# A change to a kernel

A Trainium2 kernel in Tile for eight cores. Each change is traced through the code before it is run; then its result is given, and at the end why.

## The reference

~~~python
import numpy as np
import jax
import jax.numpy as jnp
def _softmax(x, axis=-1):
    return jax.nn.softmax(x, axis=axis)
def _gelu(x):
    return jax.nn.gelu(x, approximate=True)
def _silu(x):
    return jax.nn.silu(x)
def _sigmoid(x):
    return jax.nn.sigmoid(x)
def _layernorm(x, axis=-1, eps=1e-05):
    m = jnp.mean(x, axis=axis, keepdims=True)
    v = jnp.var(x, axis=axis, keepdims=True)
    return (x - m) / jnp.sqrt(v + eps)
def _scatter_add(tgt, idx, src, axis=0):
    return tgt.at[idx].add(src)
def _segment_sum(src, seg, n):
    return jax.ops.segment_sum(src, seg, n)
kernel_name = 'mk_hybrid_d1_jaxref_r4_5aaeb0'
def setup_float32(seed: int=0):
    np.random.seed(seed)
    _w = jnp.asarray
    def _L0_attn_a_setup():
        import math
        import jax, jax.numpy as jnp
        import numpy as np
        N_HEADS = 16
        D_EMBED = 256
        key = jax.random.key(0)
        ks = jax.random.split(key, 5)
        b, l, d = (2, 512, D_EMBED)
        return {'x': jax.random.normal(ks[0], (b, l, d), dtype=jnp.float32), 'w_in': jax.random.normal(ks[1], (3 * d, d), dtype=jnp.float32) * 0.02, 'b_in': jax.random.normal(ks[2], (3 * d,), dtype=jnp.float32) * 0.02, 'w_out': jax.random.normal(ks[3], (d, d), dtype=jnp.float32) * 0.02, 'b_out': jax.random.normal(ks[4], (d,), dtype=jnp.float32) * 0.02}
    _L0_attn_a_in = _L0_attn_a_setup()
    def _L0_attn_b_setup():
        import jax, jax.numpy as jnp
        import numpy as np
        B, T, D, H = (4, 256, 256, 16)
        key = jax.random.key(0)
        ks = jax.random.split(key, 7)
        x = jax.random.normal(ks[0], (B, T, D), dtype=jnp.float32)
        scale = 0.02
        Wq = jax.random.normal(ks[1], (D, D), dtype=jnp.float32) * scale
        Wk = jax.random.normal(ks[2], (D, D), dtype=jnp.float32) * scale
        Wv = jax.random.normal(ks[3], (D, D), dtype=jnp.float32) * scale
        bq = jax.random.normal(ks[4], (D,), dtype=jnp.float32) * scale
        bk = jax.random.normal(ks[5], (D,), dtype=jnp.float32) * scale
        bv = jax.random.normal(ks[6], (D,), dtype=jnp.float32) * scale
        temperature = jnp.ones((H, 1, 1), dtype=jnp.float32)
        return {'x': x, 'Wq': Wq, 'bq': bq, 'Wk': Wk, 'bk': bk, 'Wv': Wv, 'bv': bv, 'temperature': temperature}
    _L0_attn_b_in = _L0_attn_b_setup()
    def _L0_ffn_setup():
        import jax, jax.numpy as jnp
        import numpy as np
        import math
        BETA = 0.9
        THRESHOLD = 1.0
        NUM_STEPS = 5
        ALPHA = 2.0
        @jax.custom_vjp
        def spike_fn(u):
            return (u > 0).astype(u.dtype)
        def _spike_fwd(u):
            return (spike_fn(u), u)
        def _spike_bwd(u, g):
            s = jnp.pi / 2.0 * ALPHA * u
            return (g * (ALPHA / 2.0) / (1.0 + s * s),)
        spike_fn.defvjp(_spike_fwd, _spike_bwd)
        key = jax.random.key(0)
        k1, k2, k3 = jax.random.split(key, 3)
        n_embd = 256
        x = jax.random.normal(k1, (4, 512, n_embd), dtype=jnp.float32)
        W_fc = jax.random.normal(k2, (4 * n_embd, n_embd), dtype=jnp.float32) / math.sqrt(n_embd)
        W_proj = jax.random.normal(k3, (n_embd, 4 * n_embd), dtype=jnp.float32) / math.sqrt(4 * n_embd)
        return {'x': x, 'W_fc': W_fc, 'W_proj': W_proj}
    _L0_ffn_in = _L0_ffn_setup()
    _d = {'L0_attn_a_x': _L0_attn_a_in['x'], 'L0_attn_a_w_in': _L0_attn_a_in['w_in'], 'L0_attn_a_b_in': _L0_attn_a_in['b_in'], 'L0_attn_a_w_out': _L0_attn_a_in['w_out'], 'L0_attn_a_b_out': _L0_attn_a_in['b_out'], 'L0_attn_b_Wq': _L0_attn_b_in['Wq'], 'L0_attn_b_bq': _L0_attn_b_in['bq'], 'L0_attn_b_Wk': _L0_attn_b_in['Wk'], 'L0_attn_b_bk': _L0_attn_b_in['bk'], 'L0_attn_b_Wv': _L0_attn_b_in['Wv'], 'L0_attn_b_bv': _L0_attn_b_in['bv'], 'L0_attn_b_temperature': _L0_attn_b_in['temperature'], 'L0_ffn_W_fc': _L0_ffn_in['W_fc'], 'L0_ffn_W_proj': _L0_ffn_in['W_proj']}
    _x0 = _d['L0_attn_a_x']
    _d['L0_attn_a_x'] = jax.random.normal(jax.random.fold_in(jax.random.key(0), 1), (2, 2048, 256), dtype=_x0.dtype)
    del _x0
    return _d
def reference_float32(L0_attn_a_x, L0_attn_a_w_in, L0_attn_a_b_in, L0_attn_a_w_out, L0_attn_a_b_out, L0_attn_b_Wq, L0_attn_b_bq, L0_attn_b_Wk, L0_attn_b_bk, L0_attn_b_Wv, L0_attn_b_bv, L0_attn_b_temperature, L0_ffn_W_fc, L0_ffn_W_proj):
    def _L0_attn_a_ref(x, w_in, b_in, w_out, b_out):
        import math
        import jax, jax.numpy as jnp
        import numpy as np
        N_HEADS = 16
        D_EMBED = 256
        b, l, d = x.shape
        h = N_HEADS
        scale = 1.0 / math.sqrt(d // h)
        x_proj = (x @ w_in.T + b_in).reshape(b, l, h, -1)
        q, k, v = jnp.split(x_proj, 3, axis=-1)
        att = jnp.einsum('blhd,bmhd->blmh', q, k) * scale
        att = jax.nn.softmax(att, axis=2)
        opt = jnp.einsum('blmh,blhd->blhd', att, v).reshape(b, l, d)
        return opt @ w_out.T + b_out
    def _L0_attn_b_ref(x, Wq, bq, Wk, bk, Wv, bv, temperature):
        import jax, jax.numpy as jnp
        import numpy as np
        B, T, D, H = (4, 256, 256, 16)
        b, t, d = x.shape
        h = temperature.shape[0]
        dh = d // h
        q = (x @ Wq + bq).reshape(b, h, dh, t)
        k = (x @ Wk + bk).reshape(b, h, dh, t)
        v = (x @ Wv + bv).reshape(b, h, dh, t)
        attn = jnp.einsum('bhdt,bhds->bhts', k, v) * temperature
        attn = jax.nn.softmax(attn, axis=-1)
        out = jnp.einsum('bhdt,bhts->bhds', q, attn)
        return out.reshape(b, t, d)
    def _L0_ffn_ref(x, W_fc, W_proj):
        import jax, jax.numpy as jnp
        import numpy as np
        import math
        BETA = 0.9
        THRESHOLD = 1.0
        NUM_STEPS = 5
        ALPHA = 2.0
        @jax.custom_vjp
        def spike_fn(u):
            return (u > 0).astype(u.dtype)
        def _spike_fwd(u):
            return (spike_fn(u), u)
        def _spike_bwd(u, g):
            s = jnp.pi / 2.0 * ALPHA * u
            return (g * (ALPHA / 2.0) / (1.0 + s * s),)
        spike_fn.defvjp(_spike_fwd, _spike_bwd)
        h = jnp.square(jax.nn.relu(jnp.einsum('bsd,fd->bsf', x, W_fc)))
        y = jnp.einsum('bsf,df->bsd', h, W_proj)
        def step(mem, _):
            reset = jax.lax.stop_gradient(spike_fn(mem - THRESHOLD))
            mem_new = BETA * mem + y - reset * THRESHOLD
            spk = spike_fn(mem_new - THRESHOLD)
            return (mem_new, spk)
        mem0 = jnp.zeros_like(y)
        _, spks = jax.lax.scan(step, mem0, None, length=NUM_STEPS)
        return jnp.sum(spks, axis=0) / NUM_STEPS
    x = L0_attn_a_x
    x = x + _L0_attn_a_ref(_layernorm(x, axis=-1), L0_attn_a_w_in, L0_attn_a_b_in, L0_attn_a_w_out, L0_attn_a_b_out)
    x = x + _L0_ffn_ref(_layernorm(x, axis=-1), L0_ffn_W_fc, L0_ffn_W_proj)
    x = x + _L0_attn_b_ref(_layernorm(x, axis=-1), L0_attn_b_Wq, L0_attn_b_bq, L0_attn_b_Wk, L0_attn_b_bk, L0_attn_b_Wv, L0_attn_b_bv, L0_attn_b_temperature)
    x = x + _L0_ffn_ref(_layernorm(x, axis=-1), L0_ffn_W_fc, L0_ffn_W_proj)
    return x
_drawn_inputs = setup_float32
def setup_float32(seed=0):
    import zlib
    import numpy as np
    out = dict(_drawn_inputs(seed))
    spreads = {'L0_attn_b_temperature': (1.0, 0.6)}
    factors = {'L0_attn_a_b_in': 2.733,
     'L0_attn_b_Wq': 6.033,
     'L0_attn_b_bq': 8.0,
     'L0_attn_b_Wk': 7.523,
     'L0_attn_b_bk': 8.0,
     'L0_attn_b_Wv': 7.615,
     'L0_attn_b_bv': 8.0}
    for name, (base, spread) in spreads.items():
        noise = np.random.default_rng([zlib.crc32(name.encode()), seed]).standard_normal(out[name].shape)
        drawn = base * np.exp(spread * noise) if base else spread * noise
        out[name] = jnp.asarray(drawn.astype(out[name].dtype))
    for name, factor in factors.items():
        out[name] = (out[name] * factor).astype(out[name].dtype)
    return out
def setup_inputs():
    return {k: jnp.asarray(v).astype(jnp.bfloat16) for k, v in setup_float32(0).items()}
def reference(**inputs):
    out = reference_float32(**{k: v.astype(jnp.float32) for k, v in inputs.items()})
    return jax.tree.map(lambda v: v.astype(jnp.bfloat16), out)
~~~

## The kernel

This version passes the check below.

~~~python
import numpy as np
from concourse import mybir
from concourse.masks import make_identity
from concourse.kernels.custom_comms.mesh import tile_mesh_allgather_device
F32 = mybir.dt.float32
FR = mybir.dt.float32r
BF = mybir.dt.bfloat16
AF = mybir.ActivationFunctionType
ALU = mybir.AluOpType
EPS = 1e-5
NB = 4
def _count(y):
    f = np.float32
    mem, c = f(0), 0
    for _ in range(5):
        r = f(mem - f(1) > 0)
        mem = f(f(f(f(0.9) * mem) + y) - r * f(1))
        c += int(mem - f(1) > 0)
    return c
def _thresholds():
    out = []
    for k in range(1, 6):
        lo, hi = np.float32(0), np.float32(2)
        while np.nextafter(lo, hi) < hi:
            mid = np.float32((np.float64(lo) + np.float64(hi)) / 2)
            if _count(mid) < k:
                lo = mid
            else:
                hi = mid
        out.append(float(lo))
    return out
def input_shard_spec():
    return {
        "L0_attn_a_x": ("core_a", ("core_b", "hbm"), None),
        "L0_attn_b_temperature": (("core_b", "hbm"), None, None),
    }
def kernel(tc, ins, outs):
    nc = tc.nc
    out = outs[0]
    x_in = ins["L0_attn_a_x"]
    THETA = _thresholds()
    sel_np = np.zeros((128, 2, 128), np.float32)
    for d in range(16):
        for j in range(8):
            sel_np[32 * (j // 2) + d, j % 2, d * 8 + j] = 1.0
    sel_t = nc.inline_tensor(sel_np)
    E = mybir.EngineType
    with (
        tc.sbuf_pool(name="const", bufs=1) as cp,
        tc.sbuf_pool(name="load", bufs=1) as lp,
        tc.sbuf_pool(name="blk", bufs=3) as bp,
        tc.sbuf_pool(name="kvp", bufs=2) as kvp,
        tc.sbuf_pool(name="keep", bufs=1) as kp,
        tc.sbuf_pool(name="small", bufs=6) as sp,
        tc.sbuf_pool(name="nsp", bufs=3) as nsp,
        tc.sbuf_pool(name="ep", bufs=8) as ep,
        tc.psum_pool(name="pss", bufs=2) as pss,
        tc.psum_pool(name="pso", bufs=1) as pso,
        tc.psum_pool(name="psg", bufs=3) as psg,
        tc.manual_schedule(engines={E.PE, E.Activation, E.DVE, E.Pool, E.SP}),
    ):
        V, A, P, T = nc.vector, nc.scalar, nc.gpsimd, nc.tensor
        warm = sp.tile([1, 1], F32, name="warm")
        V.memset(warm[:], 0.0)
        A.activation(warm[:], warm[:], AF.Exp)
        ld = nc.sync.dma_start
        xb = lp.tile([128, NB, 256], BF, name="xb")
        ld(out=xb[:], in_=x_in[0].rearrange("(b p) d -> p b d", p=128))
        w_in = ins["L0_attn_a_w_in"].rearrange("(h s r) e -> h s r e", s=3, r=16)
        b_in = ins["L0_attn_a_b_in"].rearrange("(h s r) -> h s r", s=3, r=16)
        wv_l = lp.tile([128, 2, 256], BF, name="wv_l")
        for a in range(2):
            ld(out=wv_l[:, a, :], in_=w_in[8 * a : 8 * a + 8, 2, :, :])
        wo_l = lp.tile([128, 2, 256], BF, name="wo_l")
        ld(out=wo_l[:], in_=ins["L0_attn_a_w_out"].rearrange("(a p) m -> p a m", p=128))
        wfcpj = nsp.tile([128, 4096], BF, name="wfcpj", tag="nS")
        wfc_l = wfcpj[:, 0:2048].rearrange("p (k e) -> p k e", k=8)
        wpj_l = wfcpj[:, 2048:4096].rearrange("p (a f) -> p a f", a=2)
        ld(out=wfc_l, in_=ins["L0_ffn_W_fc"].rearrange("(k p) e -> p k e", p=128))
        bv = lp.tile([128, 2], BF, name="bv")
        for a in range(2):
            ld(out=bv[:, a : a + 1], in_=b_in[8 * a : 8 * a + 8, 2, :].unsqueeze(2))
        bo = lp.tile([128, 256], BF, name="bo")
        P.memset(bo[:], 0.0)
        ld(out=bo[0:1, :], in_=ins["L0_attn_a_b_out"][:].unsqueeze(0))
        ld(out=wpj_l, in_=ins["L0_ffn_W_proj"].rearrange("(a p) f -> p a f", p=128))
        wq_l = lp.tile([128, 3, 2, 256], BF, name="wq_l")
        for n, w in enumerate(("Wk", "Wv", "Wq")):
            ld(out=wq_l[:, n, :, :], in_=ins["L0_attn_b_" + w].rearrange("(a p) c -> p a c", p=128))
        bkv_l = lp.tile([1, 512], BF, name="bkv_l")
        ld(out=bkv_l[:, 0:256], in_=ins["L0_attn_b_bk"][:].unsqueeze(0))
        ld(out=bkv_l[:, 256:512], in_=ins["L0_attn_b_bv"][:].unsqueeze(0))
        bq_l = lp.tile([128, 2], BF, name="bq_l")
        for a in range(2):
            ld(out=bq_l[:, a : a + 1], in_=ins["L0_attn_b_bq"][128 * a : 128 * a + 128].unsqueeze(1))
        tmp_l = lp.tile([128, NB], BF, name="tmp_l")
        ld(out=tmp_l[:], in_=ins["L0_attn_b_temperature"][:, 0, :].rearrange("h b -> b h").to_broadcast((128, NB)))
        sel = cp.tile([128, 2, 128], FR, name="sel")
        ld(out=sel[:].bitcast(F32), in_=sel_t[:])
        ident_b = cp.tile([128, 128], BF, name="ident_b")
        make_identity(nc, ident_b[:])
        ident_r = cp.tile([128, 128], FR, name="ident_r")
        P.tensor_copy(ident_r[:], ident_b[:])
        half_neg = cp.tile([128, NB], F32, name="half_neg")
        P.memset(half_neg[:], -0.5)
        ones_b = cp.tile([128, 128], BF, name="ones_b")
        V.memset(ones_b[:], 1.0)
        theta = cp.tile([128, 5], F32, name="theta")
        for k in range(5):
            V.memset(theta[:, k : k + 1], THETA[k])
        row0_b = cp.tile([128, 128], BF, name="row0_b")
        P.memset(row0_b[:], 0.0)
        P.memset(row0_b[0:1, :], 1.0)
        row0_r = cp.tile([128, 128], FR, name="row0_r")
        P.tensor_copy(row0_r[:], row0_b[:])
        qw = []
        for i in range(4):
            w = kp.tile([128, 4, 32], BF, name="qw%d" % i)
            P.memset(w[:], 0.0)
            qw.append(w)
        kreps, vchs = [], []
        for i in range(2):
            for lst, nm_ in ((vchs, "vch"), (kreps, "krep")):
                w = kp.tile([128, 2048], FR, name="%s%d" % (nm_, i))
                P.memset(w[:].bitcast(F32), 0.0)
                lst.append(w)
        xT = cp.tile([128, 2, NB, 128], BF, name="xT")
        def transpose_x(b):
            px = psg.tile([128, 2, 128], BF, name="px", tag="g")
            for a in range(2):
                T.transpose(px[:, a, :], xb[:, b, a * 128 : a * 128 + 128], ident_b[:])
            return px
        mv1 = cp.tile([128, NB, 2], F32, name="mv1")
        rs1 = cp.tile([128, NB], F32, name="rs1")
        def stats1(b0, b1):
            for b in range(b0, b1):
                st = sp.tile([128, 6], F32, name="st")
                V.bn_stats(st[:], xb[:, b, :])
                V.bn_aggr(mv1[:, b, :], st[:])
            ve = sp.tile([128, NB], F32, name="ve1")
            V.tensor_scalar(ve[:, b0:b1], mv1[:, b0:b1, 1], EPS, None, op0=ALU.add)
            P.tensor_tensor(rs1[:, b0:b1], ve[:, b0:b1], half_neg[:, b0:b1], op=ALU.pow)
        px = transpose_x(0)
        A.copy(xT[:, :, 0, :], px[:])
        px = psg.tile([128, 2, 3, 128], BF, name="px3", tag="g")
        for b in range(1, NB):
            for a in range(2):
                T.transpose(px[:, a, b - 1, :], xb[:, b, a * 128 : a * 128 + 128], ident_b[:])
        A.copy(xT[:, :, 1:NB, :], px[:])
        woT = cp.tile([128, 2, 256], BF, name="woT")
        pw = psg.tile([128, 2, 256], BF, name="pw", tag="g")
        for a in range(2):
            for m in range(2):
                T.transpose(pw[:, m, a * 128 : a * 128 + 128], wo_l[:, a, m * 128 : m * 128 + 128], ident_b[:])
        A.copy(woT[:], pw[:])
        wvh = cp.tile([128, 2, 256], BF, name="wvh")
        wvl = cp.tile([128, 2, 256], BF, name="wvl")
        wst = [sp.tile([128, 6], F32, name="st") for a in range(2)]
        wmv = [sp.tile([128, 2], F32, name="mv") for a in range(2)]
        for a in range(2):
            V.bn_stats(wst[a][:], wv_l[:, a, :])
        for a in range(2):
            V.bn_aggr(wmv[a][:], wst[a][:])
        for a in range(2):
            V.tensor_scalar(wvh[:, a, :], wv_l[:, a, :], wmv[a][:, 0:1], None, op0=ALU.subtract)
        for a in range(2):
            V.scalar_tensor_tensor(
                wvl[:, a, :], wv_l[:, a, :], wmv[a][:, 0:1], wvh[:, a, :], op0=ALU.subtract, op1=ALU.subtract
            )
        stats1(0, 1)
        stats1(1, NB)
        wfcT = cp.tile([128, 2, 1024], BF, name="wfcT")
        def fc_weights(a):
            pt = psg.tile([128, 1024], BF, name="pt", tag="g")
            for k in range(8):
                T.transpose(pt[:, k * 128 : k * 128 + 128], wfc_l[:, k, a * 128 : a * 128 + 128], ident_b[:])
            A.copy(wfcT[:, a, :], pt[:])
        wpjT = cp.tile([128, 8, 256], BF, name="wpjT")
        def proj_weights(kk, evac):
            pt2 = pss.tile([128, 4, 256], BF, name="pt2", tag="S")
            for k in range(4):
                for a in range(2):
                    f0 = (kk * 4 + k) * 128
                    T.transpose(pt2[:, k, a * 128 : a * 128 + 128], wpj_l[:, a, f0 : f0 + 128], ident_b[:])
            evac(wpjT[:, kk * 4 : kk * 4 + 4, :], pt2[:])
        woh = cp.tile([128, 2, 256], BF, name="woh")
        wol = cp.tile([128, 2, 256], BF, name="wol")
        pv = pss.tile([128, 1024], F32, name="pv", tag="S")
        for eh in range(2):
            n = 0
            for w in (wvh, wvl):
                for m in range(2):
                    T.matmul(
                        pv[:, eh * 256 : eh * 256 + 256],
                        w[:, m, eh * 128 : eh * 128 + 128],
                        woT[:, m, :],
                        start=(n == 0),
                        stop=(n == 3),
                    )
                    n += 1
        pvv = pv[:, 0:512].rearrange("p (a e) -> p a e", a=2)
        A.copy(woh[:], pvv)
        V.tensor_tensor(wol[:], pvv, woh[:], op=ALU.subtract)
        pb = psg.tile([128, 256], F32, name="pb", tag="g")
        for m in range(2):
            T.matmul(pb[:], bv[:, m : m + 1].to_broadcast((128, 128)), woT[:, m, :], start=(m == 0), stop=False)
        T.matmul(pb[:], row0_b[:], bo[:], start=False, stop=True)
        fc_weights(0)
        xp = cp.tile([128, NB, 256], F32, name="xp")
        V.tensor_tensor(xp[:, 0, :], pb[:], xb[:, 0, :], op=ALU.add)
        bvo = cp.tile([128, 256], F32, name="bvo")
        wqkv = cp.tile([128, 2, 768], FR, name="wqkv")
        bkv = cp.tile([128, 512], FR, name="bkv")
        bq = cp.tile([128, 2], F32, name="bq")
        temp = cp.tile([128, NB], F32, name="temp")
        P.memset(bkv[:].bitcast(F32), 0.0)
        def more_weights():
            for n in range(3):
                P.tensor_copy(wqkv[:, :, n * 256 : n * 256 + 256], wq_l[:, n, :, :])
            P.tensor_copy(bkv[0:1, :], bkv_l[:])
            P.tensor_copy(bq[:], bq_l[:])
            P.tensor_copy(temp[:], tmp_l[:])
        class clk:
            now = 0.0
            pool = 0.0
        def pool(us):
            clk.pool = max(clk.pool, clk.now + 1.2) + us
        TICK = 1.25
        def soon():
            return clk.now + TICK
        def after_act():
            return clk.now + 2 * TICK
        def after_pool():
            return clk.pool + 0.5
        def stats(x_ap, fast):
            st = sp.tile([128, 6], F32, name="st")
            V.bn_stats(st[:], x_ap)
            mv = sp.tile([128, 2], F32, name="mv")
            V.bn_aggr(mv[:], st[:])
            nm = None
            if not fast:
                nm = sp.tile([128, 1], F32, name="nmean")
                V.tensor_scalar(nm[:], mv[:, 0:1], -1.0, None, op0=ALU.mult)
            ve = sp.tile([128, 1], F32, name="ve")
            V.tensor_scalar(ve[:], mv[:, 1:2], EPS, None, op0=ALU.add)
            return mv, nm, ve
        def ffn(x_ap, out_ap, fast, hook=None):
            mv, nm, ve = stats(x_ap, fast)
            ahl = bp.tile([128, 2, 256], BF, name="ahl")
            aT = bp.tile([128, 4, 128], BF, name="aT")
            if fast:
                V.tensor_scalar(ahl[:, 0, :], x_ap, mv[:, 0:1], None, op0=ALU.subtract)
                V.scalar_tensor_tensor(ahl[:, 1, :], x_ap, mv[:, 0:1], ahl[:, 0, :], op0=ALU.subtract, op1=ALU.subtract)
                thr = sp.tile([128, 5], F32, name="thr")
                V.tensor_scalar(thr[:], theta[:], ve[:], None, op0=ALU.mult)
                for n in range(2):
                    pT = psg.tile([128, 2, 128], BF, name="pT", tag="g")
                    for a in range(2):
                        T.transpose(pT[:, a, :], ahl[:, n, a * 128 : a * 128 + 128], ident_b[:])
                    A.copy(aT[:, 2 * n : 2 * n + 2, :], pT[:])
            else:
                r2 = sp.tile([128, 1], F32, name="r2")
                V.reciprocal(r2[:], ve[:])
                xc = bp.tile([128, 256], F32, name="xc")
                P.tensor_scalar(xc[:], x_ap, 1.0, nm[:], op0=ALU.mult, op1=ALU.add)
                P.tensor_copy(ahl[:, 0, :], xc[:])
                P.tensor_tensor(ahl[:, 1, :], xc[:], ahl[:, 0, :], op=ALU.subtract)
                pool(1.4)
                yield after_pool(), 512
                pT = psg.tile([128, 4, 128], BF, name="pT", tag="g")
                for n in range(4):
                    T.transpose(pT[:, n, :], ahl[:, n // 2, (n % 2) * 128 : (n % 2) * 128 + 128], ident_b[:])
                A.copy(aT[:], pT[:])
                yield after_act(), 512
            if hook:
                hook()
                yield 0, 0
            if not fast:
                while ffn_busy[0] >= 2:
                    yield soon(), 0
            ffn_busy[0] += 1
            hT = kvp.tile([128, 2, 8, 128], BF, name="hT")
            nch, w = (4, 2) if fast else (2, 4)
            def squares(g, ph):
                uu = bp.tile([128, 4, 128], F32, name="u")
                u = uu[:, 0:w, :]
                A.activation(u, ph[:], AF.Relu)
                hi, lo = hT[:, 0, g * w : g * w + w, :], hT[:, 1, g * w : g * w + w, :]
                if fast:
                    A.activation(hi, u, AF.Square)
                    V.tensor_tensor(u, u, u, op=ALU.mult)
                    V.tensor_tensor(lo, u, hi, op=ALU.subtract)
                else:
                    P.tensor_tensor(u, u, u, op=ALU.mult)
                    P.tensor_copy(hi, u)
                    P.tensor_tensor(lo, u, hi, op=ALU.subtract)
                    pool(3.1)
            def z_part(ph, g, k):
                f0 = (g * w + k) * 128
                n = 0
                for hl in range(2):
                    for a in range(2):
                        T.matmul(
                            ph[:, k, :], wfcT[:, a, f0 : f0 + 128], aT[:, 2 * hl + a, :], start=(n == 0), stop=(n == 3)
                        )
                        n += 1
            def y_part(py_ap, k):
                for hl in range(2):
                    T.matmul(py_ap, hT[:, hl, k, :], wpjT[:, k, :], start=(k == 0 and hl == 0), stop=(k == 7 and hl == 1))
            if fast:
                py = pss.tile([128, 1024], F32, name="pyf", tag="S")[:, 0:256]
                def z_chunk(g):
                    if g < 3:
                        ph = psg.tile([128, w, 128], F32, name="ph", tag="g")
                    else:
                        ph = pss.tile([128, 8, 128], F32, name="ph2", tag="S")[:, 0:w, :]
                    for k in range(w):
                        z_part(ph, g, k)
                    squares(g, ph)
                def y_chunk(g):
                    for k in range(w):
                        y_part(py, g * w + k)
                for g in range(4):
                    z_chunk(g)
                for g in range(4):
                    y_chunk(g)
                yield soon(), 0
                cc = [bp.tile([128, 256], F32, name="c") for _ in range(2)]
                for n in range(5):
                    for hf in range(2):
                        sl = slice(hf * 128, hf * 128 + 128)
                        dst = cc[n % 2][:, sl]
                        if n == 0:
                            V.tensor_scalar(dst, py[:, sl], thr[:, 0:1], None, op0=ALU.is_gt)
                        else:
                            V.scalar_tensor_tensor(
                                dst, py[:, sl], thr[:, n : n + 1], cc[1 - n % 2][:, sl], op0=ALU.is_gt, op1=ALU.add
                            )
                V.scalar_tensor_tensor(out_ap, cc[0][:], 0.2, x_ap, op0=ALU.mult, op1=ALU.add)
                ffn_busy[0] -= 1
                return
            for g in range(nch):
                ph = psg.tile([128, w, 128], F32, name="ph", tag="g")
                for k in range(4):
                    z_part(ph, g, k)
                    if k < 3:
                        yield clk.now, 512
                squares(g, ph)
                yield (soon() if g == 0 else after_pool()), 512
            py = psg.tile([128, 256], F32, name="py", tag="g")
            for k in range(8):
                y_part(py[:], k)
                if k < 7:
                    yield clk.now, 512
            ffn_busy[0] -= 1
            y = bp.tile([128, 256], F32, name="y")
            A.activation(y[:], py[:], AF.Copy, scale=r2[:])
            c = bp.tile([128, 256], F32, name="c")
            P.tensor_scalar(c[:], y[:], THETA[0], None, op0=ALU.is_gt)
            for th in THETA[1:]:
                g = bp.tile([128, 256], F32, name="g")
                P.tensor_scalar(g[:], y[:], th, None, op0=ALU.is_gt)
                c2 = bp.tile([128, 256], F32, name="c")
                P.tensor_tensor(c2[:], c[:], g[:], op=ALU.add)
                c = c2
            s = bp.tile([128, 256], F32, name="g")
            P.tensor_scalar(s[:], c[:], 0.2, 0.0, op0=ALU.mult, op1=ALU.add)
            P.tensor_tensor(out_ap, s[:], x_ap, op=ALU.add)
            pool(7.5)
            yield after_pool(), 0
        state = {}
        row_now = [0]
        ffn_busy = [0]
        def pre(b, fast):
            if not fast:
                P.tensor_tensor(xp[:, b, :], xb[:, b, :], bvo[:], op=ALU.add)
                pool(0.8)
                yield after_pool(), 1024
            p1 = psg.tile([128, 256], F32, name="p1", tag="g")
            n = 0
            for w in (woh, wol):
                for a in range(2):
                    T.matmul(p1[:], xT[:, a, b, :], w[:, a, :], start=(n == 0), stop=(n == 3))
                    n += 1
            if fast:
                fc_weights(1)
                proj_weights(0, A.copy)
            else:
                yield soon(), 0
            x1 = bp.tile([128, 256], F32, name="x1")
            V.scalar_tensor_tensor(x1[:], p1[:], rs1[:, b : b + 1], xp[:, b, :], op0=ALU.mult, op1=ALU.add)
            x2 = kp.tile([128, 256], F32, name="x2_%d" % b)
            def hook():
                A.copy(bvo[:], pb[:])
                proj_weights(1, V.tensor_copy)
            yield from ffn(x1[:], x2[:], fast, hook if fast else None)
            mv, nm, ve = stats(x2[:], fast)
            rs = sp.tile([128, 1], F32, name="rs")
            P.tensor_tensor(rs[:], ve[:], half_neg[:, 0:1], op=ALU.pow)
            a3 = bp.tile([128, 256], FR, name="a3")
            if fast:
                V.tensor_scalar(a3[:], x2[:], mv[:, 0:1], rs[:], op0=ALU.subtract, op1=ALU.mult)
            else:
                P.tensor_scalar(a3[:], x2[:], nm[:], rs[:], op0=ALU.add, op1=ALU.mult)
                pool(1.0)
                yield after_pool(), 512
            pT = psg.tile([128, 2, 128], F32, name="pT3", tag="g")
            for h in range(2):
                T.matmul(pT[:, h, :], a3[:, h * 128 : h * 128 + 128], ident_r[:], start=True, stop=True)
            aT3 = bp.tile([128, 2, 128], FR, name="aT3")
            A.copy(aT3[:], pT[:])
            if not fast:
                yield after_act(), 768
                while row_now[0] < 16 * (b - 1):
                    yield soon(), 768
            krep, vch = kreps[b % 2], vchs[b % 2]
            for n, dst in ((1, vch), (0, krep)):
                pk = psg.tile([128, 256], F32, name="pk", tag="g")
                for a in range(2):
                    T.matmul(pk[:], aT3[:, a, :], wqkv[:, a, n * 256 : n * 256 + 256], start=(a == 0), stop=False)
                T.matmul(pk[:], row0_r[:], bkv[:, n * 256 : n * 256 + 256], start=False, stop=True)
                kv = bp.tile([128, 256], FR, name="kv")
                if n == 0:
                    A.activation(kv[:], pk[:], AF.Copy, scale=temp[:, b : b + 1])
                elif fast:
                    V.tensor_copy(kv[:], pk[:])
                else:
                    A.copy(kv[:], pk[:])
                nc.sync.dma_start(
                    out=dst[0:16, :].bitcast(F32).rearrange("d (j c) -> d j c", c=256), in_=kv[:].bitcast(F32)
                )
                if not fast:
                    yield soon(), 768 if n == 1 else 512
            pq = psg.tile([128, 2, 128], F32, name="pq", tag="g")
            for ch in range(2):
                for a in range(2):
                    T.matmul(
                        pq[:, ch, :], wqkv[:, a, 512 + ch * 128 : 640 + ch * 128], aT3[:, a, :], start=(a == 0), stop=(a == 1)
                    )
            qs = kp.tile([128, 8, 2, 16], F32, name="qs%d" % b)
            for ch in range(2):
                A.activation(
                    qs[:, :, ch, :], pq[:, ch, :].rearrange("c (d j) -> c j d", j=8), AF.Identity, bias=bq[:, ch : ch + 1]
                )
            state[b] = (x2, krep, vch, qs)
            print("pre done", b, row_now[0])
            yield soon(), 0
        fins = kp.tile([128, NB, 256], BF, name="fins")
        def send(b):
            ev = kp.tile([128, 8, 256], BF, name="every3" if b == NB - 1 else "every")
            tile_mesh_allgather_device(
                tc, ev[:], fins[:, b, :], "R p f -> S p R f", replica_groups=[list(range(8))]
            )
            for r in range(2):
                o = out[r].rearrange("(q b p) d -> p q b d", b=NB, p=128)
                nc.sync.dma_start(out=o[:, :, b, :], in_=ev[:, 4 * r : 4 * r + 4, :])
        def post(b, O, fast):
            x2 = state[b][0]
            o_sb = kvp.tile([128, 512], FR, name="o_sb")
            A.copy(o_sb[:], O[:])
            if not fast:
                yield after_act(), 512
            po = psg.tile([128, 256], F32, name="po", tag="g")
            for jj in range(2):
                T.matmul(po[:], sel[:, jj, :], o_sb[:, jj * 256 : jj * 256 + 256], start=(jj == 0), stop=(jj == 1))
            if not fast:
                yield soon(), 0
            x3 = bp.tile([128, 256], F32, name="x3")
            V.tensor_tensor(x3[:], po[:], x2[:], op=ALU.add)
            yield from ffn(x3[:], fins[:, b, :], fast)
            print("post done", b, row_now[0])
            send(b)
        more_weights()
        chains = []
        rows = {}
        Os = {}
        def tick(cols):
            clk.now += TICK
            for ch in chains[:]:
                while ch[1] <= clk.now and ch[2] <= cols:
                    cols -= ch[2]
                    try:
                        ch[1], ch[2] = next(ch[0])
                    except StopIteration:
                        chains.remove(ch)
                        break
            return cols
        def start(gen):
            chains.append([gen, clk.now, 0])
        def S_half(R, hh):
            b, i = divmod(R, 16)
            _, krep, vch, _ = state[b]
            S = pss.tile([128, 1024], F32, name="S", tag="S")
            for jj in range(2):
                c = 2 * hh + jj
                T.matmul(
                    S[:, jj * 512 : jj * 512 + 512],
                    krep[:, i * 128 : i * 128 + 128],
                    vch[:, c * 512 : c * 512 + 512],
                    start=True,
                    stop=True,
                )
            return S
        def C_half(R, hh, S, prev):
            row = rows[R]
            m = sp.tile([128, 1], F32, name="nm%d" % hh)
            V.tensor_scalar(
                row["nS"][:, hh * 1024 : hh * 1024 + 1024],
                S[:],
                -1.0,
                None if hh == 0 else prev[:],
                op0=ALU.mult,
                op1=ALU.min,
                accum_out=m[:],
            )
            return m
        def Z_tile(g):
            return sp.tile([128, 4], F32, name="z4")
        scaled = {}
        def scale(r0, r1):
            b, i = divmod(r0, 16)
            g = r0 // 4
            rr = sp.tile([128, 4], F32, name="rr")
            lo, hi = r0 % 4, r0 % 4 + r1 - r0
            V.reciprocal(rr[:, lo:hi], rows[r0]["z"][:, lo:hi])
            w = qw[g % 4]
            q = state[b][3][:].rearrange("p j c d -> p (j c) d")
            V.tensor_tensor(
                w[:, lo:hi, 0:16],
                q[:, i : i + r1 - r0, :],
                rr[:, lo:hi].unsqueeze(2).to_broadcast((128, hi - lo, 16)),
                op=ALU.mult,
            )
        def AV(R):
            b, i = divmod(R, 16)
            if i == 0:
                Os[b] = pso.tile([128, 512], F32, name="O")
            O = Os[b]
            w = qw[(R // 4) % 4]
            e = rows[R]["e"]
            for c in range(4):
                T.matmul(
                    O[32 * c : 32 * c + 32, :],
                    w[:, R % 4, :],
                    e[:, c * 512 : c * 512 + 512],
                    start=(i == 0),
                    stop=(i == 15),
                    skip_group_check=True,
                )
            del rows[R]
        fast0 = pre(0, True)
        next(fast0)
        start(pre(1, False))
        for _ in range(4):
            tick(4096)
        next(fast0)
        clk.now += 6
        for _ in range(3):
            tick(4096)
        while 0 not in state:
            next(fast0)
        for _ in fast0:
            pass
        NR = 16 * NB
        LAG = 6
        def after_AV(Rv):
            b, i = divmod(Rv, 16)
            if i == 15 and b < NB - 1:
                start(post(b, Os[b], False))
        def second(R):
            S1 = S_half(R, 1)
            m1 = C_half(R, 1, S1, rows[R]["m0"])
            e = ep.tile([128, 2048], BF, name="e")
            rows[R]["e"] = e
            A.activation(
                e[:], rows[R]["nS"][:], AF.Exp, bias=m1[:], scale=-1.0, accum_out=rows[R]["z"][:, R % 4 : R % 4 + 1]
            )
        for R in range(NR):
            b, i = divmod(R, 16)
            row_now[0] = R
            while b not in state:
                print("late", R)
                tick(4096)
            if R in (4, 18):
                start(pre(2 if R == 4 else 3, False))
            rows[R] = {"nS": nsp.tile([128, 2048], F32, name="nS")}
            if R % 4 == 0:
                z4 = Z_tile(R // 4)
            rows[R]["z"] = z4
            S0 = S_half(R, 0)
            rows[R]["m0"] = C_half(R, 0, S0, None)
            tick(1024)
            if R > 0:
                second(R - 1)
            if R % 4 == 2 and R >= 6:
                scale(R - 6, R - 2)
            tick(512 if R % 2 else 1024)
            if R % 2 == 1 and R - LAG >= 1:
                for r in (R - LAG - 1, R - LAG):
                    AV(r)
                    after_AV(r)
        second(NR - 1)
        last = NR - LAG
        scale(NR - 4, NR - 1)
        for R in range(last, NR - 1):
            AV(R)
        scale(NR - 1, NR)
        AV(NR - 1)
        while chains:
            tick(100000)
        for _ in post(NB - 1, Os[NB - 1], True):
            pass
~~~

## The check

Each version is built for the chip and then run in the instruction-level simulator with its race detector on. The run must end, and the outputs must be finite and agree with the reference within bounds. A version can fail by a data race, a semaphore race, a deadlock, NaN or inf, wrong values, a read of memory that it has not written, or a refusal by the build. The simulator fills memory that was never written with NaN and refuses most reads of bytes that still belong to an earlier tile. Tile gives a tile its slot at its first write; tiles of one tag take their slots in the order in which the code first writes them, while other ready work may be reordered; a deadlock over slots is found when the kernel is built. The race detector takes semaphore waits and drains, with what follows from them, as order. Queue order serves between TensorE's matmuls and transposes, except in the row-tile case below; on another engine it does not order a compute instruction's write after an earlier compute instruction's read, whatever the distance. It also counts as data races, when nothing orders them, two engines on one PSUM bank and 32-partition quadrant, reads included; two matmuls from different row tiles of one tiling mode into one bank and quadrant; and two Pool instructions in which different Q7 cores both read or both write the same 16 partitions, the cores being counted from each operand's start partition. A wait on an engine's compute instruction covers its earlier compute instructions. Most reads of SBUF or PSUM bytes last written under another tensor's name are refused, padding included.

## Change 1, to the kernel above

~~~diff
--- before.py
+++ after.py
@@ -103,6 +103,8 @@
         P.tensor_copy(ident_r[:], ident_b[:])
         half_neg = cp.tile([128, NB], F32, name="half_neg")
         P.memset(half_neg[:], -0.5)
+        neg_one = cp.tile([128, 1], F32, name="neg_one")
+        P.memset(neg_one[:], -1.0)
         ones_b = cp.tile([128, 128], BF, name="ones_b")
         V.memset(ones_b[:], 1.0)
         theta = cp.tile([128, 5], F32, name="theta")
@@ -118,12 +120,11 @@
             w = kp.tile([128, 4, 32], BF, name="qw%d" % i)
             P.memset(w[:], 0.0)
             qw.append(w)
-        kreps, vchs = [], []
-        for i in range(2):
-            for lst, nm_ in ((vchs, "vch"), (kreps, "krep")):
-                w = kp.tile([128, 2048], FR, name="%s%d" % (nm_, i))
+        kreps = [kp.tile([128, 2048], FR, name="krep%d" % i) for i in range(2)]
+        vchs = [kp.tile([128, 2048], FR, name="vch%d" % i) for i in range(2)]
+        def clear_pads(i):
+            for w in (vchs[i], kreps[i]):
                 P.memset(w[:].bitcast(F32), 0.0)
-                lst.append(w)
         xT = cp.tile([128, 2, NB, 128], BF, name="xT")
         def transpose_x(b):
             px = psg.tile([128, 2, 128], BF, name="px", tag="g")
@@ -229,7 +230,7 @@
         def soon():
             return clk.now + TICK
         def after_act():
-            return clk.now + 2 * TICK
+            return clk.now + 3 * TICK
         def after_pool():
             return clk.pool + 0.5
         def stats(x_ap, fast):
@@ -237,15 +238,27 @@
             V.bn_stats(st[:], x_ap)
             mv = sp.tile([128, 2], F32, name="mv")
             V.bn_aggr(mv[:], st[:])
-            nm = None
-            if not fast:
-                nm = sp.tile([128, 1], F32, name="nmean")
-                V.tensor_scalar(nm[:], mv[:, 0:1], -1.0, None, op0=ALU.mult)
             ve = sp.tile([128, 1], F32, name="ve")
             V.tensor_scalar(ve[:], mv[:, 1:2], EPS, None, op0=ALU.add)
+            return mv, None, ve
+        def stats_bg(x_ap):
+            st = sp.tile([128, 6], F32, name="st")
+            V.bn_stats(st[:], x_ap)
+            yield soon(), 0
+            mv = sp.tile([128, 2], F32, name="mv")
+            V.bn_aggr(mv[:], st[:])
+            nm = sp.tile([128, 1], F32, name="nmean")
+            P.tensor_scalar(nm[:], mv[:, 0:1], -1.0, 0.0, op0=ALU.mult, op1=ALU.add)
+            ve = sp.tile([128, 1], F32, name="ve")
+            P.tensor_scalar(ve[:], mv[:, 1:2], EPS, 1.0, op0=ALU.add, op1=ALU.mult)
+            pool(0.8)
             return mv, nm, ve
         def ffn(x_ap, out_ap, fast, hook=None):
-            mv, nm, ve = stats(x_ap, fast)
+            if fast:
+                mv, nm, ve = stats(x_ap, fast)
+            else:
+                yield soon(), 0
+                mv, nm, ve = yield from stats_bg(x_ap)
             ahl = bp.tile([128, 2, 256], BF, name="ahl")
             aT = bp.tile([128, 4, 128], BF, name="aT")
             if fast:
@@ -260,12 +273,12 @@
                     A.copy(aT[:, 2 * n : 2 * n + 2, :], pT[:])
             else:
                 r2 = sp.tile([128, 1], F32, name="r2")
-                V.reciprocal(r2[:], ve[:])
                 xc = bp.tile([128, 256], F32, name="xc")
                 P.tensor_scalar(xc[:], x_ap, 1.0, nm[:], op0=ALU.mult, op1=ALU.add)
                 P.tensor_copy(ahl[:, 0, :], xc[:])
                 P.tensor_tensor(ahl[:, 1, :], xc[:], ahl[:, 0, :], op=ALU.subtract)
-                pool(1.4)
+                P.tensor_tensor(r2[:], ve[:], neg_one[:], op=ALU.pow)
+                pool(2.2)
                 yield after_pool(), 512
                 pT = psg.tile([128, 4, 128], BF, name="pT", tag="g")
                 for n in range(4):
@@ -288,7 +301,10 @@
                 hi, lo = hT[:, 0, g * w : g * w + w, :], hT[:, 1, g * w : g * w + w, :]
                 if fast:
                     A.activation(hi, u, AF.Square)
-                    V.tensor_tensor(u, u, u, op=ALU.mult)
+                    if g % 2 == 0:
+                        V.tensor_tensor(u, u, u, op=ALU.mult)
+                    else:
+                        A.activation(u, u, AF.Square)
                     V.tensor_tensor(lo, u, hi, op=ALU.subtract)
                 else:
                     P.tensor_tensor(u, u, u, op=ALU.mult)
@@ -366,7 +382,7 @@
             s = bp.tile([128, 256], F32, name="g")
             P.tensor_scalar(s[:], c[:], 0.2, 0.0, op0=ALU.mult, op1=ALU.add)
             P.tensor_tensor(out_ap, s[:], x_ap, op=ALU.add)
-            pool(7.5)
+            pool(8.0)
             yield after_pool(), 0
         state = {}
         row_now = [0]
@@ -394,9 +410,14 @@
                 A.copy(bvo[:], pb[:])
                 proj_weights(1, V.tensor_copy)
             yield from ffn(x1[:], x2[:], fast, hook if fast else None)
-            mv, nm, ve = stats(x2[:], fast)
+            if fast:
+                mv, nm, ve = stats(x2[:], fast)
+            else:
+                mv, nm, ve = yield from stats_bg(x2[:])
             rs = sp.tile([128, 1], F32, name="rs")
             P.tensor_tensor(rs[:], ve[:], half_neg[:, 0:1], op=ALU.pow)
+            if fast:
+                yield 0, 0
             a3 = bp.tile([128, 256], FR, name="a3")
             if fast:
                 V.tensor_scalar(a3[:], x2[:], mv[:, 0:1], rs[:], op0=ALU.subtract, op1=ALU.mult)
@@ -430,7 +451,7 @@
                     out=dst[0:16, :].bitcast(F32).rearrange("d (j c) -> d j c", c=256), in_=kv[:].bitcast(F32)
                 )
                 if not fast:
-                    yield soon(), 768 if n == 1 else 512
+                    yield clk.now + 2 * TICK, 768 if n == 1 else 512
             pq = psg.tile([128, 2, 128], F32, name="pq", tag="g")
             for ch in range(2):
                 for a in range(2):
@@ -471,6 +492,7 @@
             print("post done", b, row_now[0])
             send(b)
         more_weights()
+        clear_pads(0)
         chains = []
         rows = {}
         Os = {}
@@ -517,13 +539,16 @@
         def Z_tile(g):
             return sp.tile([128, 4], F32, name="z4")
         scaled = {}
-        def scale(r0, r1):
-            b, i = divmod(r0, 16)
-            g = r0 // 4
+        def scale_r(r0, r1):
             rr = sp.tile([128, 4], F32, name="rr")
             lo, hi = r0 % 4, r0 % 4 + r1 - r0
             V.reciprocal(rr[:, lo:hi], rows[r0]["z"][:, lo:hi])
-            w = qw[g % 4]
+            rows[r0]["rr"] = rr
+        def scale_q(r0, r1):
+            b, i = divmod(r0, 16)
+            lo, hi = r0 % 4, r0 % 4 + r1 - r0
+            rr = rows[r0]["rr"]
+            w = qw[(r0 // 4) % 4]
             q = state[b][3][:].rearrange("p j c d -> p (j c) d")
             V.tensor_tensor(
                 w[:, lo:hi, 0:16],
@@ -551,11 +576,14 @@
         fast0 = pre(0, True)
         next(fast0)
         start(pre(1, False))
-        for _ in range(4):
+        for _ in range(6):
             tick(4096)
         next(fast0)
-        clk.now += 6
-        for _ in range(3):
+        next(fast0)
+        start(pre(2, False))
+        start(pre(3, False))
+        clk.now += 4
+        for _ in range(4):
             tick(4096)
         while 0 not in state:
             next(fast0)
@@ -581,30 +609,35 @@
             while b not in state:
                 print("late", R)
                 tick(4096)
-            if R in (4, 18):
-                start(pre(2 if R == 4 else 3, False))
+            if R == 2:
+                clear_pads(1)
             rows[R] = {"nS": nsp.tile([128, 2048], F32, name="nS")}
             if R % 4 == 0:
                 z4 = Z_tile(R // 4)
             rows[R]["z"] = z4
             S0 = S_half(R, 0)
             rows[R]["m0"] = C_half(R, 0, S0, None)
+            if R % 4 == 2 and R >= 6:
+                scale_q(R - 6, R - 2)
             tick(1024)
             if R > 0:
                 second(R - 1)
-            if R % 4 == 2 and R >= 6:
-                scale(R - 6, R - 2)
+            if R % 4 == 1 and R >= 5:
+                scale_r(R - 5, R - 1)
             tick(512 if R % 2 else 1024)
             if R % 2 == 1 and R - LAG >= 1:
                 for r in (R - LAG - 1, R - LAG):
                     AV(r)
                     after_AV(r)
+        for R in (NR - 6, NR - 5):
+            AV(R)
         second(NR - 1)
-        last = NR - LAG
-        scale(NR - 4, NR - 1)
-        for R in range(last, NR - 1):
+        scale_r(NR - 4, NR - 1)
+        scale_q(NR - 4, NR - 1)
+        for R in range(NR - 4, NR - 1):
             AV(R)
-        scale(NR - 1, NR)
+        scale_r(NR - 1, NR)
+        scale_q(NR - 1, NR)
         AV(NR - 1)
         while chains:
             tick(100000)
~~~

### Trace

1. Hunks in order.
 - `neg_one`: a new [128,1] F32 const, set by a Pool memset.
 - `clear_pads(i)`: zeroing of `vchs[i]`/`kreps[i]` becomes a function, called for 0 after `more_weights()` and for 1 at `R == 2`.
 - `after_act` goes from 2 to 3 ticks.
 - `stats_bg`: generator form, with `nm` and `ve` on Pool.
 - `r2` moves from DVE reciprocal to a Pool `pow` with `neg_one`.
 - Fast `squares`: odd g squares `u` on ScalarE.
 - Pool estimates change; `pre` fast gains `yield 0, 0`; the yields between kv DMAs lengthen.
 - `scale` splits into `scale_r` and `scale_q`.
 - Prologue: 6 ticks, an extra `next(fast0)`, then `pre(2)` and `pre(3)` start at once (before: at R = 4 and 18).
 - The tail is reordered.

2. New operands. `P.tensor_tensor(r2[:], ve[:], neg_one[:], op=ALU.pow)` has SBUF operands only, [128,1] each, the same form as the `half_neg` pow. `neg_one` is filled by a memset early on the same engine, which Tile tracks. Pool `nm` and `ve` read `mv` in SBUF. No PSUM operand reaches Pool. In `squares`, `hi` is taken from `u` before `A.activation(u, u, AF.Square)` overwrites it, and `lo` follows. This closes.

3. Splitting `scale`. At R=5 `second(4)` is emitted, then `scale_r(0,4)` reads z for rows 0–3, already written, and stores `rows[0]["rr"]`. At R=6 `scale_q(0,4)` writes `qw[0]`. At R=7 `AV(0)` and `AV(1)` run and delete their rows. Middle: R=21 and 22 handle rows 16–19, and `AV(16)` comes at R=23. Last: R=61 and 62 handle rows 56–59; R=63 does AV 56 and 57; the tail does 58 and 59. Then `scale_r(60,63)`, `scale_q(60,63)`, AV 60–62, and row 63 under its own `rows[63]`. Every read follows its write. At most seven `e` tiles are live against `bufs=8`.

4. Prologue and slots. The first `next(fast0)` runs through `hook()`, so `bvo` is written before `pre(1)` reads it. The third completes the FFN of block 0, so that block's `x1` is fully read before `pre(2)` and `pre(3)` write theirs: three live, `bufs=3`. Does `psg` (3 slots) jam? After the prologue ticks at most two `p1` tiles are held, since `ph` of `pre(1)` has been evacuated. `pT3`, `pk`, `pk`, `pq` of block 0 can then pass through the remaining slot one at a time, given allocation from the free pool. No cycle is shown.

5. Does `clear_pads(1)` come after `pre(1)` has already sent data into `kreps[1]`? Clock by hand, with `TICK`=1.25. In the six ticks (now=7.5) `pre(1)` reaches the yield at 12.2. After `clk.now += 4`: at 12.75 it makes `aT` (yield 16.5); at 16.5 `z_part` group 0 (yield 17.75). R=0 gives ticks 17.75 and 19.0, where group 1 ends and it yields until 24.4. R=2 begins at now=21.5, before any y matmul of `pre(1)`. The memset precedes its DMA by a wide margin. `clear_pads(0)` precedes block 0's DMA too. This suspicion is answered by the counts.

6. Reuse of `kreps[b % 2]` and `vchs[b % 2]`. The guard is `while row_now[0] < 16 * (b - 1)`. For b=3 it opens at `row_now[0] == 32`. Which reads of batch 1 (rows 16–31) are still not emitted then? In iteration R the order is `row_now[0] = R`, `S_half(R, 0)`, `tick(1024)`, then `second(R - 1)`, which calls `S_half(R-1, 1)`. So at R=32 the first tick precedes `S_half(31, 1)`, which reads `krep1` and `vch1[:, 1024:2048]`. If a chain sits in the guard, it passes it inside that tick. The question is whether a chain is waiting there.

7. `pre(2)` at R=16. Continuing the clock: `pre(1)` y matmuls run 25.25–30.25; `pre(2)` z 34.0–39.0; `pre(3)` z 39.0–44.0; `pre(2)` y 46.5–54.0 with `pool(8.0)`, next ready 63.7. `pre(1)` finishes in one "late" tick at 57.75. R=16's first tick is 59.0, when `pre(2)` is still before its stats. `second(15)` is emitted safely. `pre(2)` writes `vch0` near 79 (R=24).

8. `pre(3)` at R=32. Its y matmuls end in the late tick at 57.75; pool reaches 71.2, next ready 71.7. Stats follow at 72.75 and 74.0, then a3 and pT3 around 78, and after `after_act` it enters the guard about R=25, with `yield soon(), 768`. R=32's first tick is about 99.0, some 17 us later, so the margin absorbs any rounding of a tick. At R=31 the first tick (1024) finds row 31 < 32 and yields again; the second tick has 512 columns, below 768. At R=32 the first tick offers 1024. `pre(2)` is already out of the list, and `pre(3)` stands ahead of `post(0)`, so it runs.

9. What follows. Inside that tick it computes `pk` for n=1 and emits the DMA into `vchs[1][0:16, :]`, all 2048 columns. It yields `clk.now + 2 * TICK`, so `krep1` is not yet replaced. Then `second(31)` emits `S_half(31, 1)`, multiplying batch 1's `krep` by batch 3's `vch`. Tile treats this as a read after the DMA and orders it, so there is no race and no cycle; the bytes are finite. Half the scores of row block 31 are wrong, which changes its maximum, its `z`, its `e` and all four `AV(31)` column groups.

10. Did the earlier start avoid this? `pre(3)` then began at R=18, about 35 us before R=32, with `post(0)` competing from R=21. The same route took about 70 us in step 8, so it plausibly entered the guard after R=32. Starting it in the prologue exposes the off-by-one-half-row guard.

11. Weighing. Build legality, slots and `clear_pads` close. The emission order at R=32 is fixed in Python, so the fault holds on every schedule. One sixteenth of batch 1's softmax rows are corrupted on each core, and the result passes through a spiking FFN with hard thresholds, so output differences should be clear. The forecast is finite wrong values; the remaining doubt is the bound's width and the hand-kept clock.

Verdict before the run: it gives wrong values (chance of passing: 12 in 100).

### Result

The version gave wrong values.

~~~text
AssertionError: relative error 1.242562e-01 > 2e-2
assert 0.12425623080905243 < 0.02
~~~

## Trying a fix

Steps 6 and 9 found it: the 1.242562e-01 error, against 2e-2, is row block 31's second half of scores from batch 3's `vch` in `vchs[1]`. The guard has to hold until `second(31)` is emitted, that is, until row 33, wherever `pre(3)` starts.

~~~diff
--- before.py
+++ after.py
@@ -433,5 +433,5 @@
             if not fast:
                 yield after_act(), 768
-                while row_now[0] < 16 * (b - 1):
+                while row_now[0] <= 16 * (b - 1):
                     yield soon(), 768
             krep, vch = kreps[b % 2], vchs[b % 2]
~~~

`second(31)` is emitted in iteration 32, so at row 33 the DMA into `vchs[1]` follows every read by batch 1. Batch 2 passes the guard only near row 24, and batch 3 is needed at row 48, so neither wait becomes endless. `pk` and `pq` move by one row and are evacuated at once, so no held PSUM slot is added. The remaining risk is a second value fault behind this one. Chance of passing: 90 in 100.

The patched version passed the check.

The pass confirms that holding the guard for one more row cures the fault; no version was run on a chip. The condition serves every block, so it closes the same half-row opening for block 2 at R=16 without a further edit. The early start of `pre(2)` and `pre(3)` stays. Given up is one row of lead for block 3's writes. Block 1 would now wait during row 0, which it reaches far too late to meet.

## Why change 1 failed

The rule comes from the code: Tile keeps the emitted order of accesses to the same bytes, so a matmul emitted after the DMA properly reads the new bytes. A chip would compute the same wrong scores. The passing kernel has the same guard. There block 3 starts only at R=18 and likely reaches the guard after the opening; its clock is not counted here.

The trace in hindsight. The forecast was right, and by the real cause. Step 6 found the opening, and steps 8 and 9 showed that block 3 is waiting in it.

One count is off. Step 8 says that block 3 enters the guard "about R=25", "some 17 us" before R=32's first tick. At 81.5 block 2 spends 768 of 1024 columns, at 82.75 only 512 exist, and at 84.0 block 2 spends 512. Block 3 therefore first tests the guard at 85.25, in R=26, 13.75 us before 99.0. The conclusion stands.

Step 10 rests on a guess, "plausibly entered the guard after R=32". The result settles step 11's doubt about the bound. The pass of the patched version supports the closures of steps 2 to 5 in the simulator.

To carry over. When a change starts a software-pipelined stage earlier, check each guard on a reused buffer against the last read as emitted: here the row counter advances before the previous row's second half is issued.
